# A change to a kernel

A Trainium2 kernel in Tile. Each change is traced through the code before it is run; then its result is given, and at the end why.

## The reference

~~~python
import numpy as np
import jax
import jax.numpy as jnp
def _softmax(x, axis=-1):
    return jax.nn.softmax(x, axis=axis)
def _gelu(x):
    return jax.nn.gelu(x, approximate=True)
def _silu(x):
    return jax.nn.silu(x)
def _sigmoid(x):
    return jax.nn.sigmoid(x)
def _layernorm(x, axis=-1, eps=1e-05):
    m = jnp.mean(x, axis=axis, keepdims=True)
    v = jnp.var(x, axis=axis, keepdims=True)
    return (x - m) / jnp.sqrt(v + eps)
def _scatter_add(tgt, idx, src, axis=0):
    return tgt.at[idx].add(src)
def _segment_sum(src, seg, n):
    return jax.ops.segment_sum(src, seg, n)
kernel_name = 'mk_seq_preln_d1_jaxref_r8_f338ad'
def setup_inputs(seed: int=0):
    np.random.seed(seed)
    _w = jnp.asarray
    def _L0_attn_setup():
        import jax, jax.numpy as jnp
        import numpy as np
        B, S, E, H, D = (4, 256, 128, 16, 64)
        def _large_negative_number(dtype):
            return jnp.asarray(-0.7 * jnp.finfo(dtype).max, dtype=dtype)
        key = jax.random.key(seed)
        k1, k2, k3 = jax.random.split(key, 3)
        x = jax.random.normal(k1, (B, S, E), dtype=jnp.float32)
        qkv_w = jax.random.normal(k2, (E, H, 3 * D), dtype=jnp.float32) * (1.0 / np.sqrt(E))
        qkv_b = jnp.zeros((H, 3 * D), dtype=jnp.float32)
        out_w = jax.random.normal(k3, (H, D, E), dtype=jnp.float32) * (1.0 / np.sqrt(H * D))
        out_b = jnp.zeros((E,), dtype=jnp.float32)
        return {'x': x, 'qkv_w': qkv_w, 'qkv_b': qkv_b, 'out_w': out_w, 'out_b': out_b}
    _L0_attn_in = _L0_attn_setup()
    def _L0_ffn_setup():
        import jax, jax.numpy as jnp
        import numpy as np
        TOP_K = 2
        def _ffn(x, gw, uw, dw):
            return jax.nn.silu(x @ gw.T) * (x @ uw.T) @ dw.T
        key = jax.random.key(seed)
        ks = jax.random.split(key, 8)
        w = lambda k, shape: jax.random.normal(k, shape, jnp.float32) * 0.02
        return dict(x=jax.random.normal(ks[0], (4, 256, 128), jnp.float32), gate_w=w(ks[1], (8, 128)), expert_gate=w(ks[2], (8, 352, 128)), expert_up=w(ks[3], (8, 352, 128)), expert_down=w(ks[4], (8, 128, 352)), shared_gate=w(ks[5], (352, 128)), shared_up=w(ks[6], (352, 128)), shared_down=w(ks[7], (128, 352)))
    _L0_ffn_in = _L0_ffn_setup()
    _d = {'L0_attn_x': _L0_attn_in['x'], 'L0_attn_qkv_w': _L0_attn_in['qkv_w'], 'L0_attn_qkv_b': _L0_attn_in['qkv_b'], 'L0_attn_out_w': _L0_attn_in['out_w'], 'L0_attn_out_b': _L0_attn_in['out_b'], 'L0_ffn_gate_w': _L0_ffn_in['gate_w'], 'L0_ffn_expert_gate': _L0_ffn_in['expert_gate'], 'L0_ffn_expert_up': _L0_ffn_in['expert_up'], 'L0_ffn_expert_down': _L0_ffn_in['expert_down'], 'L0_ffn_shared_gate': _L0_ffn_in['shared_gate'], 'L0_ffn_shared_up': _L0_ffn_in['shared_up'], 'L0_ffn_shared_down': _L0_ffn_in['shared_down']}
    _x0 = _d['L0_attn_x']
    _d['L0_attn_x'] = jax.random.normal(jax.random.fold_in(jax.random.key(seed), 1), (1, 2048, 128), dtype=_x0.dtype)
    del _x0
    return _d
def reference(L0_attn_x, L0_attn_qkv_w, L0_attn_qkv_b, L0_attn_out_w, L0_attn_out_b, L0_ffn_gate_w, L0_ffn_expert_gate, L0_ffn_expert_up, L0_ffn_expert_down, L0_ffn_shared_gate, L0_ffn_shared_up, L0_ffn_shared_down):
    def _L0_attn_ref(x, qkv_w, qkv_b, out_w, out_b):
        import jax, jax.numpy as jnp
        import numpy as np
        B, S, E, H, D = (4, 256, 128, 16, 64)
        def _large_negative_number(dtype):
            return jnp.asarray(-0.7 * jnp.finfo(dtype).max, dtype=dtype)
        qkv = jnp.einsum('bse,ehd->bshd', x, qkv_w) + qkv_b
        q, k, v = jnp.split(qkv, 3, axis=-1)
        logits = jnp.einsum('bqhd,bkhd->bhqk', q, k)
        logits = logits / jnp.sqrt(jnp.asarray(q.shape[-1], logits.dtype))
        mask = jnp.tril(jnp.ones((q.shape[1], q.shape[1]), dtype=jnp.bool_))
        logits = jnp.where(mask, logits, _large_negative_number(logits.dtype))
        probs = jax.nn.softmax(logits, axis=-1)
        attn = jnp.einsum('bhqk,bkhd->bqhd', probs, v)
        return jnp.einsum('bqhd,hde->bqe', attn, out_w) + out_b
    def _L0_ffn_ref(x, gate_w, expert_gate, expert_up, expert_down, shared_gate, shared_up, shared_down):
        import jax, jax.numpy as jnp
        import numpy as np
        TOP_K = 2
        def _ffn(x, gw, uw, dw):
            return jax.nn.silu(x @ gw.T) * (x @ uw.T) @ dw.T
        B, S, H = x.shape
        xf = x.reshape(-1, H)
        T = xf.shape[0]
        E = expert_gate.shape[0]
        shared = _ffn(xf, shared_gate, shared_up, shared_down)
        logits = xf @ gate_w.T
        probs = jax.nn.softmax(logits, axis=-1)
        topw, topi = jax.lax.top_k(probs, TOP_K)
        topw = topw / (topw.sum(-1, keepdims=True) + 1e-20)
        comb = jnp.zeros((T, E), xf.dtype).at[jnp.arange(T)[:, None], topi].add(topw)
        def body(acc, ws):
            gw, uw, dw, wcol = ws
            return (acc + _ffn(xf, gw, uw, dw) * wcol[:, None], None)
        routed, _ = jax.lax.scan(body, jnp.zeros_like(xf), (expert_gate, expert_up, expert_down, comb.T))
        return (shared + routed).reshape(B, S, H)
    x = L0_attn_x
    x = x + _L0_attn_ref(_layernorm(x, axis=-1), L0_attn_qkv_w, L0_attn_qkv_b, L0_attn_out_w, L0_attn_out_b)
    x = x + _L0_ffn_ref(_layernorm(x, axis=-1), L0_ffn_gate_w, L0_ffn_expert_gate, L0_ffn_expert_up, L0_ffn_expert_down, L0_ffn_shared_gate, L0_ffn_shared_up, L0_ffn_shared_down)
    return x
_drawn_inputs = setup_inputs
def setup_inputs(seed=0):
    import zlib
    import numpy as np
    out = dict(_drawn_inputs(seed))
    spreads = {'L0_attn_qkv_b': (0.0, 0.1), 'L0_attn_out_b': (0.0, 0.1)}
    factors = {'L0_ffn_gate_w': 8.0,
     'L0_ffn_expert_gate': 8.0,
     'L0_ffn_expert_up': 8.0,
     'L0_ffn_expert_down': 8.0,
     'L0_ffn_shared_gate': 5.962,
     'L0_ffn_shared_up': 5.923,
     'L0_ffn_shared_down': 5.963}
    for name, (base, spread) in spreads.items():
        noise = np.random.default_rng([zlib.crc32(name.encode()), seed]).standard_normal(out[name].shape)
        drawn = base * np.exp(spread * noise) if base else spread * noise
        out[name] = jnp.asarray(drawn.astype(out[name].dtype))
    for name, factor in factors.items():
        out[name] = (out[name] * factor).astype(out[name].dtype)
    return out
~~~

## The kernel

This version passes the check below. Parts that the changes do not touch are left out, as marked.

~~~python
from contextlib import ExitStack
import concourse.bass as bass
import concourse.tile as tile
from concourse import mybir
from concourse._compat import with_exitstack
from concourse.bass import ts
from concourse.masks import make_identity
# ... lines 8 to 22 stand in the diff
    tc: tile.TileContext,
    x: bass.AP,
    qkv_w: bass.AP,
    qk_b: bass.AP,
    v_b: bass.AP,
    out_w: bass.AP,
    out_b: bass.AP,
    gate_w: bass.AP,
    w_gate: bass.AP,
# ... lines 32 to 37 stand in the diff
    _, _, H, D = qkv_w.shape
    F, NX, _ = w_down.shape
    NE = NX - 1
    NT = S // P
    NP = H // 2
    NG = S // W
    NB = W // P
    SCALE = 1.0 / D**0.5
    FCH = [(f0, min(P, F - f0)) for f0 in range(0, F, P)]
    NFC = len(FCH)
    x2 = x.rearrange("b (t p) e -> p (b t) e", p=P)
    out2 = out.rearrange("b (t p) e -> p (b t) e", p=P)
    const = ctx.enter_context(tc.tile_pool(name="const", bufs=1))
    small = ctx.enter_context(tc.tile_pool(name="small", bufs=3))
    xr = const.tile([P, NT, E], F32, name="xr")
# ... lines 53 to 56 left out
    gwT = const.tile([E, NE], F32, name="gwT")
# ... lines 58 to 60 left out
    ident = const.tile([P, P], F32, name="ident")
    make_identity(nc, ident)
    ones = const.tile([P, D], F32, name="ones")
    nc.vector.memset(ones, 1.0)
    mask = const.tile([P, W], F32, name="mask")
    nc.gpsimd.memset(mask, 0.0)
    nc.gpsimd.affine_select(
        out=mask[:, W - P :],
        in_=mask[:, W - P :],
        compare_op=ALU.is_ge,
        fill=MASKED,
        base=0,
        pattern=[[-1, P]],
        channel_multiplier=1,
    )
# ... lines 76 to 86 stand in the diff
            nc.vector.bn_stats(stats[:, t, :], xr[:, NB * g + t, :])
        for t in range(NB):
            nc.vector.bn_aggr(mv[:, t, :], stats[:, t, :])
        ve = small.tile([P, NB], F32, tag="ve", name=f"ve_{tag}{g}")
        nc.vector.tensor_scalar_add(ve, mv[:, :, 1], LN_EPS)
        rstd = small.tile([P, NB], F32, tag="rstd", name=f"rstd_{tag}{g}")
        nc.scalar.activation(rstd, ve, AF.Ln)
        nc.scalar.activation(rstd, rstd, AF.Exp, scale=-0.5)
        fix = small.tile([P, NB], F32, tag="fix", name=f"fix_{tag}{g}")
        nc.vector.tensor_mul(fix, rstd, rstd)
# ... lines 97 to 103 stand in the diff
                xr[:, NB * g + t, :],
                mv[:, t, 0:1],
                rstd[:, t : t + 1],
# ... lines 107 to 148 stand in the diff
        tot = t1("tot")
# ... lines 150 to 174 stand in the diff
        engs[1](t[:, 1, i], raw[:, i], t[:, 0, i].bitcast(F32))
    load_w(0)
    nc.scalar.dma_start(bqk, qk_b)
    nc.sync.dma_start(wo, out_w.rearrange("(j two) d e -> (two d) j e", two=2))
    nc.sync.dma_start(bvT, v_b)
    nc.sync.dma_start(ob, out_b.partition_broadcast(P))
    nc.sync.dma_start(gwT, gate_w)
    xh = once.tile([E, S], F32R, name="xh")
    xl = once.tile([E, S], F32R, name="xl")
    Q = 32
    negs = []
    for r in range(2):
# ... lines 187 to 202 stand in the diff
        return kts[(j * NG + g) % NK]
    act = nc.scalar.activation
    up, dn = slice(0, D), slice(D, 2 * D)
    def qk_parts(s, which):
        j, g = steps[s]
        held = {}
        def low(dst, rows, hi):
            nc.vector.scalar_tensor_tensor(
                dst,
                held["pq"][rows],
                bqk[rows, which, j : j + 1],
                hi.bitcast(F32),
                ALU.add,
                ALU.subtract,
            )
        def high(dst, rows):
            act(dst, held["pq"][rows], AF.Identity, bias=bqk[rows, which, j : j + 1])
        def first():
            w = whls[2 * j // QD]
            hs = slice(2 * j % QD, 2 * j % QD + 2)
            cols = ts(g, W)
# ... lines 224 to 228 left out
                qts[s] = pool.tile([P, 4, W], F32R, tag="qt", name=f"qt_{s}", bufs=4)
# ... lines 230 to 246 left out
    def v_parts(q, g):
        def half(i):
            if i == 0:
                vts[q, g] = pool.tile([P, NB, QD * D], F32, tag="vt", name=f"vt_{q}_{g}", bufs=6)
            vt, w = vts[q, g], whls[q]
            pv = bank(f"pv_{q}_{g}_{i}").rearrange("p (t c) -> p t c", t=2)
            for t in range(2):
                tok = ts(NB * g + 2 * i + t, P)
                nc.tensor.matmul(pv[:, t, :], xh[:, tok], w[:, 0, 2], start=True, stop=False)
                nc.tensor.matmul(pv[:, t, :], xh[:, tok], w[:, 1, 2], start=False, stop=False)
                nc.tensor.matmul(pv[:, t, :], xl[:, tok], w[:, 0, 2], start=False, stop=True)
            nc.scalar.copy(vt[:, 2 * i : 2 * i + 2, :], pv)
            made.add((q, g, i))
        return [(lambda i=i: half(i), 478, 0) for i in range(2)]
    mxs = {}
    def max_unit(s, b, c):
        j, g = steps[s]
        if (b, c) == (0, 0):
            mxs[s] = small.tile([P, 2, NB, NG], F32, tag="mx", name=f"mx_{s}")
        mx = mxs[s]
        last = c == g
        cw = (b + 1) * P if last else W
        for h in range(2):
            rows = slice(h * D, (h + 1) * D)
            sc = psp.tile([P, W], F32, tag="sm", name=f"sm_{s}_{b}_{c}_{h}")
            nc.tensor.matmul(
                sc[:, :cw],
                qts[s][rows, 2 * h, ts(b, P)],
                kt_of(j, c)[rows, 2 * h, :cw],
                start=True,
                stop=True,
# ... lines 278 to 284 stand in the diff
                    in1=mask[:, W - cw :],
                    scale=1.0,
                    scalar=-F32_MAX,
                    op0=ALU.add,
                    op1=ALU.max,
                    accum_out=m,
                )
            else:
                nc.vector.tensor_reduce(m, sc, AX.X, ALU.max)
    def max_parts(s):
        j, g = steps[s]
# ... lines 296 to 304 left out
        def turn():
            neg = negs[s % 2]
            pm = bank(f"pm_{s}")
            for b in range(NB):
                nc.tensor.transpose(pm[: Q + 1, ts(b, P)], neg[:, b, :], ident)
            for h in range(2):
                nc.scalar.copy(qts[s][D : D + 1, 2 * h + 1, :], pm[Q * h : Q * h + 1, :])
            maxed.add(s)
        return [(done, 0, 100), None, (turn, 956, 0)]
    accs, probs, avs = {}, {}, {}
    def order_of(g):
        return [k for t in range(NB) for k in (NB * g + t, *range(t * g, (t + 1) * g))]
    def scores(s, i):
        j, g = steps[s]
        kb = order_of(g)[i]
        q0 = max(0, kb - NB * g) * P
# ... lines 321 to 327 stand in the diff
            nc.tensor.matmul(
                st[:, q0:], kt[:, 2 * h, kc], qt[:, 2 * h, q0:], start=True, stop=False
            )
            nc.tensor.matmul(
                st[:, q0:],
                kt[: D + 1, 2 * h + 1, kc],
                qt[: D + 1, 2 * h + 1, q0:],
# ... lines 335 to 337 left out
            nc.scalar.activation(p[:, h, q0:], st[:, q0:], AF.Exp, scale=SCALE)
        if kb >= NB * g:
            d = p[:, :, q0 : q0 + P]
            nc.gpsimd.affine_select(
                out=d,
                in_=d,
                compare_op=ALU.is_ge,
                fill=0.0,
                base=0,
                pattern=[[0, 2], [1, P]],
                channel_multiplier=-1,
# ... lines 349 to 352 left out
    def times_v(s, i):
# ... lines 354 to 356 left out
        q0 = max(0, kb - NB * g) * P
        if i == 0:
            avs[s] = psp.tile([P, W], F32, tag="av", name=f"av_{s}")
        av, p = avs[s], probs[s, i]
        vt = vts[2 * j // QD, kb // NB]
        for h in range(2):
            c0 = (2 * j % QD + h) * D
            nc.tensor.matmul(
                av[h * D : (h + 1) * D, q0:],
                vt[:, kb % NB, c0 : c0 + D],
                p[:, h, q0:],
                start=(i == 0),
# ... lines 369 to 383 stand in the diff
                if a0 < a1:
                    eng.tensor_add(af[:, a0:a1], af[:, a0:a1], pf[:, a0:a1])
    def end_parts(s):
        j, g = steps[s]
        held = {}
        def total():
            acc = accs.pop(s)
            bc = held["bc"] = bank(f"bc_{s}")
            for h in range(2):
                nc.tensor.matmul(
                    bc[h * D : (h + 1) * D, :], ones, acc[:, h, :], start=True, stop=True
                )
            r = held["r"] = pool.tile([P, W], F32, tag="aT", name=f"r_{s}", bufs=3)
            act(r, bc, AF.Ln)
# ... lines 398 to 408 stand in the diff
            for b in range(NB):
                nc.tensor.matmul(
                    po[:, ts(b, P)], aT[:, ts(b, P)], wo[:, j, :], start=True, stop=True
                )
            nc.vector.tensor_add(
                xr[:, ts(g, NB), :], xr[:, ts(g, NB), :], po.rearrange("p (b e) -> p b e", b=NB)
# ... lines 415 to 421 stand in the diff
    def bias():
        pb = bank("pb")
        for j in range(NP):
            if j % 4 == 0:
                bvw = pool.tile([P, 4, P], F32, tag="aT", name=f"bvw_{j}", bufs=3)
                nc.vector.tensor_copy(bvw, bvT[:, j : j + 4].unsqueeze(2).to_broadcast([P, 4, P]))
            nc.tensor.matmul(
                pb[:, :E], bvw[:, j % 4, :], wo[:, j, :], start=(j == 0), stop=(j == NP - 1)
            )
        nc.vector.tensor_add(ob, ob, pb[:, :E])
        for g in range(NG):
# ... lines 433 to 438 stand in the diff
                part[0]()
# ... lines 440 to 445 stand in the diff
    def share(s, i):
        g = steps[s][1]
        d = order_of(g)[i] - NB * g
        return (NB - d) / NB if d >= 0 else 1.0
    LEAD = 18.0
    units = [(s, b, c) for s, (j, g) in enumerate(steps) for b in range(NB) for c in range(g + 1)]
    unit_slot, k, done_m, done_s = {}, 0, 0.0, 0.0
    unit_at = {}
    for t in range(-1, len(slots)):
        lead = 2.5 if t < 0 else min(LEAD, 8 + 0.5 * t)
        while k < len(units):
            s, b, c = units[k]
            w = (b + 1) / NB if c == steps[s][1] else 1.0
# ... lines 459 to 468 left out
    def split_part(q, i):
        if i == 0:
            pieces[q] = split_w(q, (nc.scalar.copy, nc.gpsimd.tensor_sub))
        pieces[q][i]()
    work = []
    def plan(t, parts):
        work.append((t, len(work), parts))
    for s, (j, g) in enumerate(steps):
        t0 = min(unit_slot[s, 0, 0], first[s])
        tl = unit_slot[s, NB - 1, g]
        if t0 >= 0 and (j, g) not in ((0, 0), (0, 1)):
            plan(t0 - 4, [*qk_parts(s, 0), *qk_parts(s, 1)])
# ... lines 481 to 490 stand in the diff
            plan(t + 36, [(lambda q=q: load_w(q + 1), 0, 0)])
# ... lines 492 to 497 stand in the diff
    for f in split_w(0, (nc.scalar.copy, nc.vector.tensor_sub)):
        f()
    load_w(1)
    at_once(qk_parts(0, 0) + qk_parts(0, 1))
    for u in unit_at.get(-1, []):
        max_unit(*u)
    at_once(max_parts(0))
    at_once(v_parts(0, 0))
    tokens(1)
    at_once(qk_parts(1, 0) + qk_parts(1, 1))
    at_once(v_parts(0, 1))
# ... lines 509 to 514 left out
    def take(t):
        _, n, parts = work.pop(0)
        for part in parts:
# ... lines 518 to 527 left out
    for t in range(len(slots) + LAG + 12):
# ... lines 529 to 538 left out
        while queue and queue[0][0] <= t:
            _, ca, cv = queue[0][2]
# ... lines 541 to 544 left out
        if 0 <= t - LAG < len(slots):
            s, i = slots[t - LAG]
            j, g = steps[s]
            ensure(lambda: (2 * j // QD, order_of(g)[i] // NB, 1) in made)
            times_v(s, i)
# ... lines 550 to 647 stand in the diff
    D = D3 // 3
    b = a["L0_attn_qkv_b"].reshape(H // 2, 2, 3, D)
    def with_shared(experts, shared):
        return _np.concatenate([a[experts], a[shared][None]])
    return {
        "x": a["L0_attn_x"],
        "qkv_w": a["L0_attn_qkv_w"].reshape(E, H, 3, D).transpose(0, 2, 1, 3),
        "qk_b": b[:, :, :2].transpose(1, 3, 2, 0).reshape(2 * D, 2, H // 2),
        "v_b": b[:, :, 2].transpose(1, 2, 0).reshape(2 * D, H // 2),
# ... lines 657 to 659 left out
        "w_gate": with_shared("L0_ffn_expert_gate", "L0_ffn_shared_gate").transpose(2, 0, 1),
        "w_up": with_shared("L0_ffn_expert_up", "L0_ffn_shared_up").transpose(2, 0, 1),
# ... lines 662 to 664 left out
def kernel(**inputs):
# ... lines 666 to 668 left out
    from concourse import mybir as _mybir
    from concourse.bass_utils import run_bass_kernel_spmd as _run
    nc = _bacc.Bacc("TRN2", target_bir_lowering=False, num_devices=1)
    arrays, args = {}, []
    for name, a in _laid_out({k: _np.asarray(v) for k, v in inputs.items()}).items():
        a = _np.ascontiguousarray(a)
        arrays[f"in_{name}_dram"] = a
        args.append(
            nc.dram_tensor(
                f"in_{name}_dram", a.shape, _mybir.dt.from_np(a.dtype), kind="ExternalInput"
            ).ap()
        )
# ... lines 681 to 689 stand in the diff
~~~

## The check

Each version is built for the chip and then run in the instruction-level simulator with its race detector on. The run must end, and the outputs must be finite and agree with the reference within bounds. A version can fail by a data race, a semaphore race, a deadlock, NaN or inf, wrong values, a read of memory that it has not written, or a refusal by the build. The simulator fills memory that was never written with NaN and refuses most reads of bytes that still belong to an earlier tile. Tile gives a tile its slot at its first write; tiles of one tag take their slots in the order in which the code first writes them, while other ready work may be reordered; a deadlock over slots is found when the kernel is built.

## Change 1, to the kernel above

~~~diff
--- before.py
+++ after.py
@@ -8,15 +8,16 @@
 F32 = mybir.dt.float32
 F32R = mybir.dt.float32r
 BF16 = mybir.dt.bfloat16
+I32 = mybir.dt.int32
 AF = mybir.ActivationFunctionType
 ALU = mybir.AluOpType
 AX = mybir.AxisListType
 P = 128
-ORDER = 0
 W = 512
 F32_MAX = 3.4028234663852886e38
 MASKED = -0.7 * F32_MAX
 LN_EPS = 1e-5
+TB = 256
 @with_exitstack
 def attention_then_moe(
     ctx: ExitStack,
@@ -32,6 +33,8 @@
     w_up: bass.AP,
     w_down: bass.AP,
     out: bass.AP,
+    xs: bass.AP,
+    ys: bass.AP,
 ):
     nc = tc.nc
     _, S, E = x.shape
@@ -76,11 +79,53 @@
     enum = const.tile([P, NB, NE], F32, name="enum")
     for e in range(NE):
         nc.gpsimd.memset(enum[:, :, e : e + 1], float(e - NE))
-    comb = const.tile([P, NT, NE], F32, name="comb")
+    wds = const.tile([P, NFC, E], F32, name="wds")
+    CAP = S
+    NTILE = (2 * S + NE * (TB - 1)) // TB
+    RW = E + 4
+    tok_i = const.tile([P, NT], I32, name="tok_i")
+    nc.gpsimd.iota(tok_i, pattern=[[P, NT]], base=0, channel_multiplier=1)
+    tok = const.tile([P, NT], F32, name="tok")
+    nc.vector.tensor_copy(tok, tok_i)
+    tabs_i = const.tile([P, NTILE], I32, name="tabs_i")
+    nc.gpsimd.iota(tabs_i, pattern=[[1, NTILE]], base=0, channel_multiplier=0)
+    tileno = const.tile([P, NTILE], F32, name="tileno")
+    nc.vector.tensor_copy(tileno, tabs_i)
+    ebase = const.tile([P, NB, NE], F32, name="ebase")
+    nc.vector.tensor_scalar(ebase, enum, float(NE), float(CAP), ALU.add, ALU.mult)
+    upto = const.tile([P, NE, NE], F32, name="upto")
+    nc.gpsimd.memset(upto, 1.0)
+    nc.gpsimd.affine_select(
+        out=upto,
+        in_=upto,
+        compare_op=ALU.is_ge,
+        fill=0.0,
+        base=0,
+        pattern=[[1, NE], [-1, NE]],
+        channel_multiplier=0,
+    )
+    above = const.tile([P, CAP // TB], F32, name="above")
+    nc.vector.tensor_scalar(above, tileno[:, : CAP // TB], float(TB), None, ALU.mult)
+    before = const.tile([P, P], BF16, name="before")
+    nc.gpsimd.memset(before, 1.0)
+    nc.gpsimd.affine_select(
+        out=before,
+        in_=before,
+        compare_op=ALU.is_gt,
+        fill=0.0,
+        base=0,
+        pattern=[[1, P]],
+        channel_multiplier=-1,
+    )
+    every = const.tile([P, P], BF16, name="every")
+    nc.vector.memset(every, 1.0)
+    so_far = const.tile([P, NE], BF16, name="so_far")
+    nc.vector.memset(so_far, 0.0)
+    last_xm = const.tile([P, NB, RW], F32, name="last_xm")
     psum = ctx.enter_context(tc.tile_pool(name="psum", bufs=2, space=bass.MemoryType.PSUM))
     def bank(name):
         return psum.tile([P, W], F32, tag="m", name=name)
-    def layernorm(g, tag, norm):
+    def layernorm(g, tag, xn):
         stats = small.tile([P, NB, 6], F32, tag="stats", name=f"stats_{tag}{g}")
         mv = small.tile([P, NB, 2], F32, tag="mv", name=f"mv_{tag}{g}")
         for t in range(NB):
@@ -97,7 +142,6 @@
         nc.vector.tensor_mul(fix, fix, ve)
         nc.vector.tensor_scalar(fix, fix, -0.5, 1.5, ALU.mult, ALU.add)
         nc.vector.tensor_mul(rstd, rstd, fix)
-        xn = norm.tile([P, NB, E], F32, tag="aT", name=f"xn_{tag}{g}", bufs=3)
         for t in range(NB):
             nc.vector.tensor_scalar(
                 xn[:, t, :],
@@ -107,42 +151,50 @@
                 ALU.subtract,
                 ALU.mult,
             )
-        return xn
     def transposed(g, xn, tag):
         pt = bank(f"pt_{tag}{g}")
         for t in range(NB):
             nc.tensor.transpose(pt[:, ts(t, P)], xn[:, t, :], ident)
         return pt
     def route(g, zT):
-        def t8(tag):
-            return small.tile([P, NB, NE], F32, tag=tag, name=f"{tag}_{g}")
-        def t1(tag):
-            return small.tile([P, NB], F32, tag=tag, name=f"{tag}_{g}")
+        def t8(tag, dtype=F32):
+            return small.tile([P, NB, NE], dtype, tag=tag, name=f"{tag}_{g}", bufs=1)
+        def t1(tag, dtype=F32):
+            return small.tile([P, NB], dtype, tag=tag, name=f"{tag}_{g}", bufs=1)
         def wide(t):
             return t.unsqueeze(2).to_broadcast([P, NB, NE])
         pr = bank(f"pr_{g}")
         for t in range(NB):
-            nc.tensor.matmul(
-                pr[:, ts(t, NE)], zT[:, ts(NB * g + t, P)], gwT, start=True, stop=True
-            )
+            nc.tensor.matmul(pr[:, ts(t, NE)], zT[:, ts(t, P)], gwT, start=True, stop=True)
         lg = t8("lg")
         nc.vector.tensor_copy(lg.rearrange("p t e -> p (t e)"), pr[:, : NB * NE])
         def first_best(logits, k):
             best = t1(f"best{k}")
             nc.vector.tensor_reduce(best, logits, AX.X, ALU.max)
-            eq = t8(f"eq{k}")
+            eq = t8("eq")
             nc.vector.tensor_tensor(eq, logits, wide(best), ALU.is_equal)
             nc.vector.tensor_mul(eq, eq, enum)
             low = t1(f"low{k}")
             nc.vector.tensor_reduce(low, eq, AX.X, ALU.min)
             hot = t8(f"hot{k}")
             nc.vector.tensor_tensor(hot, enum, wide(low), ALU.is_equal)
-            return best, hot
-        best, hot1 = first_best(lg, 1)
+            return best, low, hot
+        best, low1, hot1 = first_best(lg, 1)
         rest = t8("rest")
         nc.vector.scalar_tensor_tensor(rest, hot1, -0.9 * F32_MAX, lg, ALU.mult, ALU.add)
-        _, hot2 = first_best(rest, 2)
-        nc.vector.tensor_add(hot1, hot1, hot2)
+        _, _, hot2 = first_best(rest, 2)
+        hots = [hot1, hot2]
+        took = t8("took", BF16)
+        nc.vector.tensor_add(took, hot1, hot2)
+        prior = t8("prior", BF16)
+        nc.vector.tensor_copy(prior[:, 0, :], so_far)
+        for t in range(1, NB):
+            nc.vector.tensor_add(prior[:, t, :], prior[:, t - 1, :], took[:, t - 1, :])
+        nc.vector.tensor_add(so_far, prior[:, NB - 1, :], took[:, NB - 1, :])
+        pn = bank(f"pn_{g}")[:, : NB * NE]
+        flat = "p t e -> p (t e)"
+        nc.tensor.matmul(pn, before, took.rearrange(flat), start=True, stop=False)
+        nc.tensor.matmul(pn, every, prior.rearrange(flat), start=False, stop=True)
         pe = t8("pe")
         nc.vector.tensor_sub(pe, lg, wide(best))
         nc.scalar.activation(pe, pe, AF.Exp)
@@ -150,25 +202,37 @@
         nc.vector.tensor_reduce(tot, pe, AX.X, ALU.add)
         nc.vector.reciprocal(tot, tot)
         nc.vector.tensor_mul(pe, pe, wide(tot))
-        nc.vector.tensor_mul(pe, pe, hot1)
+        both = small.tile([P, 2, NB], F32, tag="both", name=f"both_{g}")
+        picked = t8("picked")
+        for k in range(2):
+            nc.vector.tensor_mul(picked, pe, hots[k])
+            nc.vector.tensor_reduce(both[:, k, :], picked, AX.X, ALU.add)
         top = t1("top")
-        nc.vector.tensor_reduce(top, pe, AX.X, ALU.add)
+        nc.vector.tensor_add(top, both[:, 0, :], both[:, 1, :])
         nc.vector.tensor_scalar_add(top, top, 1e-20)
         nc.vector.reciprocal(top, top)
-        nc.vector.tensor_mul(comb[:, ts(g, NB), :], pe, wide(top))
+        row = t8("row")
+        nc.vector.tensor_add(row, pn.rearrange("p (t e) -> p t e", t=NB), ebase)
+        rows = small.tile([P, 2, NB], F32, tag="rows", name=f"rows_{g}")
+        for k in range(2):
+            nc.vector.tensor_mul(picked, row, hots[k])
+            nc.vector.tensor_reduce(rows[:, k, :], picked, AX.X, ALU.add)
+        rows_i = small.tile([P, 2, NB], I32, tag="rows_i", name=f"rows_i_{g}")
+        nc.vector.tensor_copy(rows_i, rows)
+        return low1, both, top, rows_i
     at = ExitStack()
+    once = ctx.enter_context(tc.tile_pool(name="once", bufs=1))
     pool = at.enter_context(tc.tile_pool(name="attn", bufs=2))
     psp = at.enter_context(tc.tile_pool(name="psp", bufs=2, space=bass.MemoryType.PSUM))
-    once = at.enter_context(tc.tile_pool(name="once", bufs=1))
     QD = 4
     raws, whls = {}, {}
+    wts = [once.tile([E, 2, 3, QD, D], F32R, name=f"whl{r}") for r in range(2)]
     def load_w(q):
         raws[q] = pool.tile([E, 3, QD, D], F32, tag="wq", name=f"wq_{q}", bufs=1)
         nc.scalar.dma_start(raws[q], qkv_w[:, :, ts(q, QD), :])
     def split_w(q, engs):
         raw = raws.pop(q)
-        t = pool.tile([E, 2, 3, QD, D], F32R, tag="whl", name=f"whl_{q}")
-        whls[q] = t
+        t = whls[q] = wts[q % 2]
         return [lambda i=i: piece(raw, t, i, engs) for i in range(3)]
     def piece(raw, t, i, engs):
         engs[0](t[:, 0, i], raw[:, i])
@@ -187,16 +251,17 @@
         neg = once.tile([P, NB, Q + 1], F32, name=f"neg{r}")
         nc.vector.memset(neg, 0.0)
         negs.append(neg)
-    NK = 2 * NG - 1
-    kts = []
+    NK = 2 * NG
+    kring = once.tile([P, NK, 4, W], F32R, name="kring")
     for r in range(NK):
-        kt = once.tile([P, 4, W], F32R, name=f"kt{r}")
         for sl in (1, 3):
-            nc.scalar.activation(
-                kt[D : D + 1, sl, :], mask[D : D + 1, :], AF.Exp, scale=0.0
-            )
-        kts.append(kt)
-    steps = [(j, g) for j in range(NP) for g in range(NG)]
+            nc.gpsimd.tensor_scalar(
+                kring[D : D + 1, r, sl, :], mask[D : D + 1, :], 0.0, 1.0, ALU.mult, ALU.add
+            )
+    kts = [kring[:, r] for r in range(NK)]
+    steps = [(j, g) for j in range(NP - 2) for g in range(NG)]
+    steps += [(j, g) for g in range(NG) for j in (NP - 2, NP - 1)]
+    step_of = {jg: s for s, jg in enumerate(steps)}
     qts, vts = {}, {}
     made, maxed = set(), set()
     def kt_of(j, g):
@@ -278,7 +343,7 @@
             )
             m = mx[:, h, b, c : c + 1]
             if last:
-                junk = pool.tile([P, W], BF16, tag="junk", name=f"junk_{s}_{b}_{h}")
+                junk = pool.tile([P, W], BF16, tag="junk", name=f"junk_{s}_{b}_{h}", bufs=1)
                 nc.vector.tensor_tensor_reduce(
                     out=junk[:, :cw],
                     in0=sc[:, :cw],
@@ -321,7 +386,7 @@
         kt, kc = kt_of(j, kb // NB), ts(kb % NB, P)
         qt = qts[s]
         p = pool.tile(
-            [P, 2, W], F32, tag="acc" if i == 0 else "p", name=f"p_{s}_{i}", bufs=3 if i == 0 else 5
+            [P, 2, W], F32, tag="acc" if i == 0 else "p", name=f"p_{s}_{i}", bufs=2 if i == 0 else 4
         )
         for h in range(2):
             st = psp.tile([P, W], F32, tag="st", name=f"st_{s}_{i}_{h}")
@@ -369,15 +434,16 @@
                 stop=(i == n - 1),
             )
     def add_up(s, i):
-        g = steps[s][1]
+        j, g = steps[s]
         q0 = max(0, order_of(g)[i] - NB * g) * P
         p = probs.pop((s, i))
         if i > 0:
             acc = accs[s]
             af, pf = (x.rearrange("p h q -> p (h q)") for x in (acc, p))
-            cut = W + CUT
+            pa, cut = CUTS.get((j, g), (W, W + CUT))
             for eng, a0, a1 in (
-                (nc.gpsimd, q0, W),
+                (nc.gpsimd, q0, pa),
+                (nc.vector, max(q0, pa), W),
                 (nc.gpsimd, W + q0, max(W + q0, cut)),
                 (nc.vector, max(W + q0, cut), 2 * W),
             ):
@@ -398,11 +464,10 @@
             act(r, r, AF.Exp, scale=-1.0)
         def divide():
             bc, r = held["bc"], held["r"]
-            u = pool.tile([P, W], F32, tag="u", name=f"u_{s}", bufs=1)
+            u = held["aT"] = pool.tile([P, W], F32, tag="aT", name=f"u_{s}", bufs=3)
             nc.vector.tensor_mul(u, bc, r)
             nc.vector.scalar_tensor_tensor(u, u, 2.0, r, ALU.subtract, ALU.mult)
-            aT = held["aT"] = pool.tile([P, W], F32, tag="aT", name=f"aT_{s}", bufs=3)
-            nc.vector.scalar_tensor_tensor(aT, avs.pop(s), -1.0, u, ALU.mult, ALU.mult)
+            nc.vector.scalar_tensor_tensor(u, avs.pop(s), -1.0, u, ALU.mult, ALU.mult)
         def project():
             aT = held["aT"]
             po = bank(f"po_{s}")
@@ -415,7 +480,8 @@
             )
         return [(total, 998, 0), None, (divide, 0, 1850), None, (project, 0, 602)]
     def tokens(g):
-        xn = layernorm(g, "a", pool)
+        xn = pool.tile([P, NB, E], F32, tag="aT", name=f"xn_{g}", bufs=3)
+        layernorm(g, "a", xn)
         pt = transposed(g, xn, "a")
         nc.scalar.copy(xh[:, ts(g, W)], pt)
         nc.vector.tensor_sub(xl[:, ts(g, W)], pt, xh[:, ts(g, W)].bitcast(F32))
@@ -433,6 +499,53 @@
             nc.gpsimd.tensor_add(
                 xr[:, ts(g, NB), :], xr[:, ts(g, NB), :], ob.unsqueeze(1).to_broadcast([P, NB, E])
             )
+    zh, zl = xh, xl
+    wss = wts[(H // QD) % 2].rearrange("e x i q d -> e (x i q d)")
+    put = []
+    def sort_parts(g):
+        held = {}
+        def norm():
+            xn = held["xn"] = last_xm if g == NG - 1 else pool.tile(
+                [P, NB, RW], F32, tag="qt", name=f"xm_{g}", bufs=4
+            )
+            layernorm(g, "m", xn[:, :, :E])
+        def turn():
+            xn = held["xn"]
+            pt = bank(f"pt_m{g}")
+            for t in range(NB):
+                nc.tensor.transpose(pt[:, ts(t, P)], xn[:, t, :E], ident)
+            zT = held["zT"] = pool.tile([E, W], F32, tag="aT", name=f"zT_{g}", bufs=3)
+            cols = ts(g, W)
+            nc.scalar.copy(zT, pt)
+            nc.scalar.copy(zh[:, cols], pt)
+            nc.vector.tensor_sub(zl[:, cols], pt, zh[:, cols].bitcast(F32))
+        def pick():
+            xn = held["xn"]
+            first, both, top, held["rows"] = route(g, held["zT"])
+            nc.vector.tensor_scalar_add(xn[:, :, E], tok[:, ts(g, NB)], float(-2 * S))
+            nc.vector.tensor_scalar_add(xn[:, :, E + 1], first, float(NE))
+            for k in range(2):
+                nc.vector.tensor_mul(xn[:, :, E + 2 + k], both[:, k, :], top)
+        def send(t):
+            for k in range(2):
+                i = nc.gpsimd.indirect_dma_start(
+                    out=xs,
+                    out_offset=bass.IndirectOffsetOnAxis(ap=held["rows"][:, k, t : t + 1], axis=0),
+                    in_=held["xn"][:, t, :],
+                    in_offset=None,
+                ).ins
+                for other in put:
+                    tc.declare_no_dep(i, other, reason="no two tokens have a row in common")
+                put.append(i)
+        return [
+            (norm, 400, 3000),
+            None,
+            (turn, 956, 602),
+            None,
+            (pick, 200, 4000),
+            None,
+            *[part for t in range(NB) for part in ((lambda t=t: send(t), 0, 0), None)],
+        ]
     def at_once(parts):
         for part in parts:
             if part:
@@ -440,6 +553,7 @@
     slots = [(s, i) for s, (j, g) in enumerate(steps) for i in range(NB * (g + 1))]
     LAG = 2
     CUT = 128
+    CUTS = {(7,3):(512,512)}
     first = {}
     for t, (s, i) in enumerate(slots):
         first.setdefault(s, t)
@@ -481,10 +595,12 @@
         if tl >= 0:
             plan(tl + 1, max_parts(s))
         if 2 * j % QD == 0 and (j, g) not in ((0, 0), (0, 1)):
-            plan(first[s] - 5 if g < 2 else max(first[s] - 8, first[s - g] + 3), v_parts(2 * j // QD, g))
+            plan(first[s] - 5 if g < 2 else max(first[s] - 8, first[step_of[j, 0]] + 3), v_parts(2 * j // QD, g))
         plan(first[s] + NB * (g + 1) - 1 + LAG + 2, end_parts(s))
+        if j == NP - 1 and g < NG - 1:
+            plan(first[s] + NB * (g + 1) - 1 + LAG + 5, sort_parts(g))
     for q in range(1, H // QD):
-        t = first[NG * (q - 1) * QD // 2]
+        t = first[step_of[(q - 1) * QD // 2, 0]]
         for i in range(3):
             plan(t + 26 + 4 * i, [(lambda q=q, i=i: split_part(q, i), 400, 0)])
         if q + 1 < H // QD:
@@ -492,6 +608,29 @@
     for g in range(2, NG):
         plan(-99, [(lambda g=g: tokens(g), 478, 3000)])
     plan(2, [(bias, 0, 1200)])
+    def clear():
+        now = tc.nc.cur_bb.bb.instructions[-1]
+        i = nc.sync.dma_start(
+            xs.rearrange("(n p) c -> p n c", p=P),
+            mask[:, :RW].unsqueeze(1).to_broadcast([P, xs.shape[0] // P, RW]),
+        ).ins
+        tc.add_manual_dep(
+            i,
+            now.name,
+            mybir.DependencyInfo(mybir.DependencyClass.Sync, mybir.DependencyReason.DATA),
+            reason="the first loads go first",
+        )
+    plan(50, [(clear, 0, 0)])
+    def shared_weights():
+        raw = pool.tile([E, 2, F], F32, tag="wq", name="raw_s", bufs=1)
+        nc.sync.dma_start(raw[:, 0, :], w_gate[:, NE, :])
+        nc.sync.dma_start(raw[:, 1, :], w_up[:, NE, :])
+        for c, (f0, fn) in enumerate(FCH):
+            nc.sync.dma_start(wds[:fn, c, :], w_down[f0 : f0 + fn, NE, :])
+        raw = raw.rearrange("e k f -> e (k f)")
+        nc.scalar.copy(wss[:, : 2 * F], raw)
+        nc.gpsimd.tensor_sub(wss[:, 2 * F : 4 * F], raw, wss[:, : 2 * F].bitcast(F32))
+    plan(first[step_of[NP - 1, NG - 1]], [(shared_weights, 600, 0)])
     work.sort(key=lambda w: w[:2])
     work = [(t, n, parts) for n, (t, _, parts) in enumerate(work)]
     tokens(0)
@@ -550,98 +689,190 @@
         if 0 <= t - LAG - 1 < len(slots):
             add_up(*slots[t - LAG - 1])
     assert not work and not queue
+    at_once(sort_parts(NG - 1))
+    def table():
+        pc = bank("pc")[:, :NE]
+        nc.tensor.matmul(pc, every, so_far, start=True, stop=True)
+        def t88(name, last=NE):
+            return once.tile([P, NE, last], F32, name=name)
+        def over(t, n=NE):
+            return t.unsqueeze(1).to_broadcast([P, n, t.shape[1]])
+        nm = CAP // TB
+        count = once.tile([P, NE], F32, name="count")
+        nc.vector.tensor_copy(count, pc)
+        full = t88("full", nm)
+        nc.vector.tensor_tensor(
+            full, count.unsqueeze(2).to_broadcast([P, NE, nm]), over(above), ALU.is_gt
+        )
+        tiles = once.tile([P, NE], F32, name="tiles")
+        nc.vector.tensor_reduce(tiles, full, AX.X, ALU.add)
+        sums = t88("sums")
+        nc.vector.tensor_mul(sums, upto, over(tiles))
+        ends = once.tile([P, NE], F32, name="ends")
+        nc.vector.tensor_reduce(ends, sums, AX.X, ALU.add)
+        past = once.tile([P, NTILE, NE], F32, name="past")
+        nc.vector.tensor_tensor(
+            past, tileno.unsqueeze(2).to_broadcast([P, NTILE, NE]), over(ends, NTILE), ALU.is_ge
+        )
+        of = once.tile([P, 2, NTILE], F32, name="of")
+        nc.vector.tensor_reduce(of[:, 0, :], past, AX.X, ALU.add)
+        nc.vector.tensor_mul(past, past, over(tiles, NTILE))
+        from_ = once.tile([P, NTILE], F32, name="from_")
+        nc.vector.tensor_reduce(from_, past, AX.X, ALU.add)
+        nc.vector.tensor_sub(from_, tileno, from_)
+        nc.vector.tensor_scalar(from_, from_, float(TB), None, ALU.mult)
+        nc.vector.scalar_tensor_tensor(
+            of[:, 1, :], of[:, 0, :], float(CAP), from_, ALU.mult, ALU.add
+        )
+        nc.vector.tensor_scalar_min(of[:, 0, :], of[:, 0, :], float(NE - 1))
+        nc.vector.tensor_scalar_min(of[:, 1, :], of[:, 1, :], float(NE * CAP))
+        of_i = once.tile([P, 2, NTILE], I32, name="of_i")
+        nc.vector.tensor_copy(of_i, of)
+        return of_i
+    of = table()
     at.close()
     ffn = ctx.enter_context(tc.tile_pool(name="ffn", bufs=2))
     psf = ctx.enter_context(tc.tile_pool(name="psf", bufs=2, space=bass.MemoryType.PSUM))
-    wst = ctx.enter_context(tc.tile_pool(name="wst", bufs=2))
-    zT = ffn.tile([E, S], F32, name="zT", bufs=1)
-    zh = ffn.tile([E, S], F32R, name="zh", bufs=1)
-    zl = ffn.tile([E, S], F32R, name="zl", bufs=1)
-    for g in range(NG):
-        xn = layernorm(g, "m", ffn)
-        pt = transposed(g, xn, "m")
-        cols = ts(g, W)
-        nc.scalar.copy(zT[:, cols], pt)
-        nc.scalar.copy(zh[:, cols], pt)
-        nc.vector.tensor_sub(zl[:, cols], pt, zh[:, cols].bitcast(F32))
-        route(g, zT)
-    def weights(e):
-        raw = wst.tile([E, 2, F], F32, tag="raw", name=f"raw_{e}")
-        nc.sync.dma_start(raw[:, 0, :], w_gate[:, e, :])
-        nc.sync.dma_start(raw[:, 1, :], w_up[:, e, :])
-        wd = wst.tile([P, NFC, E], F32, tag="wd", name=f"wd_{e}")
+    raws = ffn.tile([E, NE, 2, F], F32, name="raws", bufs=1)
+    wds_all = ffn.tile([P, NE, NFC, E], F32, name="wds_all", bufs=1)
+    for e in range(0, NE, 2):
+        nc.sync.dma_start(raws[:, e : e + 2, 0, :], w_gate[:, e : e + 2, :])
+        nc.sync.dma_start(raws[:, e : e + 2, 1, :], w_up[:, e : e + 2, :])
+    for c, (f0, fn) in enumerate(FCH):
+        nc.sync.dma_start(wds_all[:fn, :, c, :], w_down[f0 : f0 + fn, :NE, :])
+    def halves(name, n):
+        def whole(k):
+            return psf.tile([P, W], F32, tag="pgu", name=f"pgu{k}_{name}", bufs=4)
+        if n == W:
+            return whole(0), whole(1)
+        t = whole(0)
+        return t[:, :n], t[:, n : 2 * n]
+    def hidden(name, n, eh, el, xh, xl):
+        h = ffn.tile([P, NFC, n], F32, tag=f"h{n}", name=f"h_{name}")
         for c, (f0, fn) in enumerate(FCH):
-            nc.sync.dma_start(wd[:fn, c, :], w_down[f0 : f0 + fn, e, :])
-        eh = wst.tile([E, 2, F], F32R, tag="eh", name=f"eh_{e}")
-        el = wst.tile([E, 2, F], F32R, tag="el", name=f"el_{e}")
-        nc.gpsimd.tensor_copy(eh, raw)
-        nc.gpsimd.tensor_sub(el, raw, eh.bitcast(F32))
-        return eh, el, wd
-    def hidden(g, e, eh, el):
-        h = ffn.tile([P, NFC, W], F32, tag="h", name=f"h_{g}_{e}")
-        cols = ts(g, W)
-        for c, (f0, fn) in enumerate(FCH):
-            pgu = []
-            for k in range(2):
-                pk = psf.tile([P, W], F32, tag=f"pgu{k}", name=f"pgu{k}_{g}_{e}_{c}")
-                wgh, wgl = eh[:, k, f0 : f0 + fn], el[:, k, f0 : f0 + fn]
-                nc.tensor.matmul(pk[:fn], wgh, zh[:, cols], start=True, stop=False)
-                nc.tensor.matmul(pk[:fn], wgh, zl[:, cols], start=False, stop=False)
-                nc.tensor.matmul(pk[:fn], wgl, zh[:, cols], start=False, stop=True)
-                pgu.append(pk)
-            sg = ffn.tile([P, W], F32, tag="sg", name=f"sg_{g}_{e}_{c}", bufs=3)
-            nc.scalar.activation(sg[:fn], pgu[0][:fn], AF.Silu)
-            nc.vector.tensor_mul(h[:fn, c, :], sg[:fn], pgu[1][:fn])
+            pg, pu = halves(f"{name}_{c}", n)
+            for k, pk in enumerate((pg, pu)):
+                fs = slice(k * F + f0, k * F + f0 + fn)
+                nc.tensor.matmul(pk[:fn], eh[:, fs], xh, start=True, stop=False)
+                nc.tensor.matmul(pk[:fn], eh[:, fs], xl, start=False, stop=False)
+                nc.tensor.matmul(pk[:fn], el[:, fs], xh, start=False, stop=True)
+            sg = ffn.tile([P, n], F32, tag=f"sg{n}", name=f"sg_{name}_{c}", bufs=2 if n == W else 3)
+            nc.scalar.activation(sg[:fn], pg[:fn], AF.Silu)
+            nc.vector.tensor_mul(h[:fn, c, :], sg[:fn], pu[:fn])
         return h
-    def down(g, e, h, wd):
-        py = psf.tile([P, NB, E], F32, tag="py", name=f"py_{g}_{e}")
-        for t in range(NB):
+    def down(name, n, h, wd):
+        py = psf.tile([P, n // P, E], F32, tag="py", name=f"py_{name}")
+        for t in range(n // P):
             for c, (f0, fn) in enumerate(FCH):
                 nc.tensor.matmul(
                     py[:, t, :],
                     h[:fn, c, ts(t, P)],
-                    wd[:fn, c, :],
+                    wd(c, fn),
                     start=(c == 0),
                     stop=(c == NFC - 1),
                 )
-        if e == NE:
-            nc.vector.tensor_add(xr[:, ts(g, NB), :], xr[:, ts(g, NB), :], py)
-        else:
-            for t in range(NB):
-                b = NB * g + t
-                nc.vector.scalar_tensor_tensor(
-                    xr[:, b, :], py[:, t, :], comb[:, b, e : e + 1], xr[:, b, :], ALU.mult, ALU.add
-                )
-    experts = [NE, *range(NE)]
-    order = [(e, g) for e in experts for g in range(NG)]
+        return py
+    ET = mybir.EngineType
+    WHY = "the kernel computes it, within these bounds"
+    AHEAD = 4
+    def value(k, i, engines, most):
+        return nc.values_load(
+            of[0:1, k, i : i + 1],
+            engines=engines,
+            min_val=0,
+            max_val=most,
+            skip_runtime_bounds_check_because=WHY,
+        )
+    def fetch(i):
+        e = value(0, i, [ET.Activation, ET.DVE, ET.PE], NE - 1)
+        r = value(1, i, [ET.SP], NE * CAP)
+        xg = ffn.tile([P, TB // P, RW], F32, tag="xg", name=f"xg_{i}", bufs=AHEAD + 4)
+        nc.sync.dma_start(xg, xs[bass.ds(r, TB), :].rearrange("(t p) c -> p t c", p=P))
+        return e, xg
+    def prepare(i, e, xg):
+        room = kts[i % 3].rearrange("p a b -> p (a b)")
+        eh, el = room[:, : 2 * F], room[:, 2 * F : 4 * F]
+        raw = raws.rearrange("p e k f -> p (e k f)")[:, bass.ds(e * (2 * F), 2 * F)]
+        nc.scalar.copy(eh, raw)
+        nc.vector.tensor_sub(el, raw, eh.bitcast(F32))
+        pt = bank(f"pt_e{i}")[:, :TB]
+        for t in range(TB // P):
+            nc.tensor.transpose(pt[:, ts(t, P)], xg[:, t, :E], ident)
+        xh, xl = room[:, 4 * F : 4 * F + TB], room[:, 4 * F + TB : 4 * F + 2 * TB]
+        nc.scalar.copy(xh, pt)
+        nc.vector.tensor_sub(xl, pt, xh.bitcast(F32))
+        to = ffn.tile([P, TB // P], I32, tag="to", name=f"to_{i}", bufs=12)
+        mine = ffn.tile([P, TB // P], F32, tag="mine", name=f"mine_{i}", bufs=2)
+        nc.vector.tensor_scalar(mine, xg[:, :, E + 1], of[:, 0, i : i + 1], None, ALU.is_equal)
+        wt = ffn.tile([P, TB // P, 2], F32, tag="wt", name=f"wt_{i}", bufs=2)
+        nc.vector.tensor_mul(wt[:, :, 0], mine, xg[:, :, E + 2])
+        nc.vector.scalar_tensor_tensor(wt[:, :, 1], mine, 0.0, xg[:, :, E + 3], ALU.is_equal, ALU.mult)
+        end = ffn.tile([P, TB // P], F32, tag="end", name=f"end_{i}", bufs=12)
+        nc.vector.tensor_add(end, wt[:, :, 0], wt[:, :, 1])
+        nc.vector.scalar_tensor_tensor(mine, mine, float(-S), xg[:, :, E], ALU.mult, ALU.add)
+        nc.vector.tensor_scalar_add(to, mine, float(3 * S))
+        return e, end, to, eh, el, xh, xl
+    got = []
+    def finish(i, tile_of, h):
+        e, end, to = tile_of[:3]
+        def wd(c, fn):
+            flat = wds_all[:fn].rearrange("p e c f -> p (e c f)")
+            return flat[:, bass.ds(e * (NFC * E) + c * E, E)]
+        py = down(f"e{i}", TB, h, wd)
+        y = ffn.tile([P, TB // P, E], F32, tag="y", name=f"y_{i}", bufs=4)
+        for t in range(TB // P):
+            nc.vector.tensor_scalar_mul(y[:, t, :], py[:, t, :], end[:, t : t + 1])
+            ins = nc.gpsimd.indirect_dma_start(
+                out=ys,
+                out_offset=bass.IndirectOffsetOnAxis(ap=to[:, t : t + 1], axis=0),
+                in_=y[:, t, :],
+                in_offset=None,
+                bounds_check=2 * S - 1,
+                oob_is_err=False,
+            ).ins
+            for other in got:
+                tc.declare_no_dep(ins, other, reason="no two results have a row in common")
+            got.append(ins)
+    jobs = [("s", g) for g in range(NG)] + [("e", i) for i in range(NTILE)]
+    fetched, ready = {}, {}
     held = None
-    ws = {experts[0]: weights(experts[0])}
-    for n, (e, g) in enumerate([*order, (None, None)]):
+    for n, (kind, i) in enumerate([*jobs, ("", 0)]):
         now = None
-        if e is not None:
-            if g == 1:
-                k = experts.index(e)
-                if k + 1 < NX:
-                    ws[experts[k + 1]] = weights(experts[k + 1])
-            eh, el, wd = ws[e]
-            now = (g, e, hidden(g, e, eh, el), wd)
+        if kind == "s":
+            cols = ts(i, W)
+            now = (
+                kind,
+                i,
+                hidden(f"s{i}", W, wss[:, : 2 * F], wss[:, 2 * F : 4 * F], zh[:, cols], zl[:, cols]),
+            )
+        elif kind == "e":
+            now = (kind, i, hidden(f"e{i}", TB, *ready[i][3:]))
+        for ahead, made, make in ((AHEAD, fetched, fetch), (2, ready, prepare)):
+            for m in range(n, min(n + ahead, len(jobs) - 1) + 1):
+                to_do = jobs[m][1]
+                if jobs[m][0] == "e" and n >= NG - 2 and to_do not in made:
+                    made[to_do] = make(to_do, *(() if make is fetch else fetched[to_do]))
         if held is not None:
-            down(*held)
-            if held[1] == experts[-1]:
-                hg = held[0]
-                nc.sync.dma_start(out2[:, ts(hg, NB), :], xr[:, ts(hg, NB), :])
+            kind, i, h = held
+            if kind == "s":
+                py = down(f"s{i}", W, h, lambda c, fn: wds[:fn, c, :])
+                nc.vector.tensor_add(xr[:, ts(i, NB), :], xr[:, ts(i, NB), :], py)
+            else:
+                finish(i, ready.pop(i), h)
         held = now
-def keep_order(tc):
-    last = {}
-    for i in list(tc.nc.cur_bb.bb.instructions):
-        if i.engine in last:
-            tc.add_manual_dep(
-                i,
-                last[i.engine],
-                mybir.DependencyInfo(mybir.DependencyClass.NoSync, mybir.DependencyReason.DATA),
-                reason="written order",
-            )
-        last[i.engine] = i.name
+    ygs = {}
+    for g in range(NG):
+        for k in range(2):
+            y = ygs[g, k] = ffn.tile([P, NB, E], F32, tag="yg", name=f"yg{k}_{g}", bufs=2 * NG)
+            (nc.sync, nc.scalar)[k].dma_start(
+                y,
+                ys[k * S + g * W : k * S + (g + 1) * W, :].rearrange("(t p) e -> p t e", p=P),
+            )
+    for g in range(NG):
+        o = xr[:, ts(g, NB), :]
+        for k in range(2):
+            nc.vector.tensor_add(o, o, ygs[g, k])
+        (nc.sync, nc.scalar)[g % 2].dma_start(out2[:, ts(g, NB), :], o)
 def _laid_out(a):
     import numpy as _np
     E, H, D3 = a["L0_attn_qkv_w"].shape
@@ -681,9 +912,11 @@
     for i, (shape, dtype) in enumerate(_OUTS):
         dt = _mybir.dt.from_np(_np.dtype(dtype))
         args.append(nc.dram_tensor(f"out_{i}_dram", shape, dt, kind="ExternalOutput").ap())
+    f32 = _mybir.dt.float32
+    args.append(nc.dram_tensor("sorted_dram", (8 * 2048 + 256, 128 + 4), f32).ap())
+    args.append(nc.dram_tensor("results_dram", (2 * 2048, 128), f32).ap())
     with _tile.TileContext(nc) as tc:
         attention_then_moe(tc, *args)
-        keep_order(tc) if ORDER else None
     r = _run(nc, [arrays], core_ids=[0])
     got = tuple(r.results[0][f"out_{i}_dram"] for i in range(len(_OUTS)))
     return got[0]
~~~

### Trace

1. The hunks in order.
   - Header: adds `I32` and `TB = 256`, and the DRAM arguments `xs` and `ys`.
   - Constants: `comb` goes. `wds`, `tok`, `tileno`, `ebase`, `upto`, `above`, `before`, `every`, `so_far` and `last_xm` come.
   - `layernorm` takes its output tile. `route` now yields destination rows, with its `t8` and `t1` tags at `bufs=1`.
   - Pool `once` outlives attention. The `whl` tiles become `wts[0..1]`.
   - The K ring becomes `kring` with `NK = 2 * NG` = 8. The step order of the last two head pairs becomes g-major.
   - `junk` goes to 1 buffer, `acc` to 2, `p` to 4. `u` joins tag `aT`. `CUTS` splits `add_up`.
   - `sort_parts` scatters to `xs`; `clear` zeroes it; `shared_weights` fills `wss`.
   - `table` builds tile metadata. The FFN runs 4 shared jobs and 23 gathered jobs, scatters to `ys`, then adds.

2. Does the rank arithmetic give distinct rows? `before[k, m]` is 1 for m > k, so the matmul counts earlier partitions. `prior[:, t]` holds the counts of earlier blocks, and `every` sums them over partitions. Per-partition counts are at most 16, exact in BF16. `(enum + 8) * 2048` is e·2048. Each expert stays inside its 2048 rows, so rows are distinct.

3. Tile table. `NTILE` = (4096 + 2040)//256 = 23, the maximum of the sum of ceilings. `upto[a, b]` is 1 for a ≥ b, so `ends` is inclusive. Tile 0 gets the first non-empty expert, from row 0 of that expert. A middle tile i gets (i − start)·256. A spare tile gives e = 8, clipped to 7, and row 16384; 16384 + 256 = 16640 is exactly the rows of `xs`. This closes inside the tensor.

4. What do filler rows hold? `clear` copies `mask[:, :132]`, which is zero because masking starts at column 384. A filler gets `to` = 6144 or 4096, both above the bound 4095, so the scatter skips it. A real token gets tok, or tok + 2048, by whether the tile's expert is its first choice. Every row of `ys` is therefore written before the final loads.

5. The int32 pointer scalar `of[:, 0, i : i + 1]` in `is_equal`: the Trainium skill's page on DVE scalar operands states that a pointer scalar is read at its own dtype and converted, exact for such small integers. Legal.

6. Space. Attention: qt 32768, vt 24576, aT 6144, wq 3072, junk 1024, acc 8192, p 16384 = 92160. `once`: 16384 + 12288 + 65536 + 1088 + about 1824 = 97120. `const`: 8192 + 4096 + 2048 + 2112 + 1536 and the small ones, about 20800. `small`: about 2700. The sum is near 212800 against about 208 KiB. Some tiles stand in omitted lines, so the total cannot be completed. Against the passing version the net growth is about 1.5 KiB. No refusal follows from the printed lines.
   The FFN pool takes about 90240 bytes, inside the 92160 released. PSUM holds 2 + 4 + 2 = 8 banks.

7. FFN rooms: `kts[i % 3]` has 2048 columns, and 4·352 + 2·256 = 1920 are used. At n = 4, `hidden` uses room 0; `ready[0]` was made at n = 2. Later `prepare` runs two ahead, so three rooms suffice. For TB, gate and up share one bank, but the gate group has stopped before the up group's `start=True`, so clearing the bits harms nothing.

8. `zh, zl = xh, xl`: `sort_parts(g)` overwrites columns of group g after step (7, g). K, Q and V of that group were formed before it; later groups need only their own columns. Closed by the new step order.

9. `wss` is `wts[0]`, filled at the start of (7, 3). Quarter 2 was its last user, and quarter 3 lives in `wts[1]`. Closed. The loop name `made` in the FFN rebinds the earlier set, after every attention closure has run; harmless.

10. Ordering of `xs`: sends are declared free of each other. Each still conflicts with `clear`, and each `fetch` conflicts with all of them. Whether the tracker keeps those edges after `declare_no_dep` is not printed. The row sets named in the reasons are truly disjoint, so no race is shown.

11. Does the K ring still hold what each step reads? `kt_of` is unchanged: `return kts[(j * NG + g) % NK]`, with NK = 8. (5, 0) maps to 20 % 8 = 4, and (7, 0) to 28 % 8 = 4. (5, 1) and (7, 1) both map to 5. So K of pair 7 must not be written before (5, 3) has finished reading pair 5.

12. Steps now run (5, 2), (5, 3), (6, 0), (7, 0), (6, 1), and so on. `units` follow the same list and run ahead of the scores by `lead`, which is 18 at that point, in work where a full block counts 1. The work of (5, 3) is 12 + 2.5 = 14.5, and of (6, 0) it is 2.5. Together 17 lies between the start of (5, 3) and the start of (7, 0), which is less than 18. The first max unit of (7, 0) thus falls about where (5, 3) begins, and `plan(t0 - 4, [*qk_parts(s, 0), *qk_parts(s, 1)])` is earlier still. `max_unit` reads `kt_of(7, 0)`, so the new K must already be there.

13. Reads still to come: `order_of(3)` = 12, 0, 1, 2, 13, 3, 4, 5, ... `scores` of (5, 3) at i = 1, 2, 3 and 5 take `kt_of(5, 0)`, ring slot 4. In written order these follow the write of K(7, 0). Tile keeps the written order of these accesses, so this is neither a race nor a slot wait, because `kring` is one permanent tile. The scores use pair 7's keys with pair 5's queries.

14. Did the old order avoid this? With NK = 7, (j, 3) replaces (j−1, 0). Work 2.5 + 6.5 + 10.5 = 19.5 lay between the end of (j−1, 3) and (j, 3), above 18. Even four slots early, at most blocks 9 to 11 were left to read. The margin existed there. A ring indexed by step number would have kept it; `j * NG + g` with interleaved pairs does not. Lines 459 to 468, which apply the lead, are omitted; the estimate uses the printed `LEAD`, `share` and `w`.

15. Size of the effect: logits stay of order 1, so nothing overflows. Heads 10 and 11, queries 1536 to 2047, weigh 512 keys wrongly. The residual moves by about 0.01, and near-tied top-2 choices then flip, giving errors of order one on those tokens.

16. Ranking: the routing, table and FFN read as sound. The early overwrite of ring slot 4 follows from the printed indices and lead, and shows as finite wrong outputs. Less certain are the omitted lead lines, the space margin and the check's tolerance. The forecast is wrong values.

Verdict before the run: it gives wrong values (chance of passing: 45 in 100).

### Result

The version gave wrong values.

~~~text
output 0 (1, 2048, 128): relative error 3.977e-02 (under 2e-2 is asked for); farthest at (0, 1767, 81): -7.8766913414001465 for 4.654425621032715
~~~

## Trying a fix

Steps 11 to 13 of the trace already found this fault. The message gives output 0 a relative error of 3.977e-02 against 2e-2, farthest at token 1767, which lies in queries 1536 to 2047 of step (5, 3), where ring slots 4 and 5 are overwritten early.

~~~diff
--- before.py
+++ after.py
@@ -266,5 +266,5 @@
     made, maxed = set(), set()
     def kt_of(j, g):
-        return kts[(j * NG + g) % NK]
+        return kts[step_of[j, g] % NK]
     act = nc.scalar.activation
     up, dn = slice(0, D), slice(D, 2 * D)
~~~

Indexed by `step_of`, (7, 0) takes slot 1 from (4, 1) and (7, 1) slot 3 from (4, 3), both last read in (4, 3). (6, 2) takes slot 4 about 10 slots or more into (5, 3), after K of (5, 0) is last read at i = 5. Steps 24 to 31 keep eight distinct slots, and no space changes. The left-out lead and queue lines remain a risk, such as `norm` running before `project`, but the token fits the ring fault. Chance of passing: 88 in 100.

The patched version passed the check.

The run confirms that values now agree within the bound; the patched version was not run on a chip. The patch cures the fault, since each K now takes the entry of the step eight before it, whose last reader comes earlier in written order by the printed indices and lead. It gives up no space and no part of the change. Lowering `LEAD` far enough could also act, at the cost of lookahead. The forecast's "about 10 slots or more" rests on the left-out lead lines, and no other hunk was tested alone.

## Why change 1 failed

The rule comes from the code: a ring entry may be rewritten only after its last reader has been written. Before the change, the pair-by-pair order kept it: work of 19.5 lay between the last step of one pair and the step that reused its first entry, more than the lookahead of 18. K is planned four slots earlier still, which is still after that last step's reads of the first entry. In that order `j * NG + g` is the step number; in the new order it is not.

`kring` is one tile and its accesses keep written order, so the program itself uses the wrong keys; a chip would compute wrong values too.

The trace in hindsight. The cause was reached. Steps 11 to 13 decided it: equal entries, the sum 17 against 18, and the reads still to come. Step 15's "weigh 512 keys wrongly" is likely too low: (7, 1) starts 14.5 + 2.5 + 2.5 + 6.5 = 26 after the start of (5, 3), so with a lead of 18 its K comes inside (5, 3) and entry 5 also suffers, likely for a part of its keys. Step 12 rested on the left-out lead lines, and step 15's "about 0.01" was a guess. The runs settle the space doubt of step 6 and the edge doubt of step 10 as far as the check goes: both versions were built and no race was reported. No second fault showed: the patched version passed with one line changed.

To carry over. When a change reorders steps over a ring indexed by a formula, recompute for each entry the distance from its last reader to its next writer in the new order, lookahead included; one permanent tile gives no slot wait to expose the overlap.
